# A change to a kernel

A Trainium2 kernel in raw Bass. Each change is traced through the code before it is run; then its result is given, and at the end why.

## The inputs

From the reference program:

~~~python
kernel_name = 'mk_gnn_resnorm_d2_gnn_r32_39ccb6'
~~~

The reference program's inputs, by name, type and shape:

~~~text
x: float32 [50000, 128]
src: int32 [25000]
dst: int32 [25000]
edge_attr_64: float32 [25000, 64]
L0_gnn_Wq: float32 [128, 128]
L0_gnn_bq: float32 [128]
L0_gnn_Wk: float32 [128, 128]
L0_gnn_bk: float32 [128]
L0_gnn_Wv: float32 [128, 128]
L0_gnn_bv: float32 [128]
L0_gnn_Wb: float32 [64, 1]
L0_gnn_bb: float32 [1]
L0_gnn_Wo: float32 [128, 128]
L0_gnn_bo: float32 [128]
L1_gnn_W: float32 [128, 128]
L1_gnn_a: float32 [256, 1]
~~~

## The kernel

This version passes the check below. Parts that the changes do not touch are left out, as marked.

~~~python
import concourse.bass as bass
from concourse import mybir
from contextlib import ExitStack
def gnn_kernel(nc, x, src, dst, edge_attr, Wq, bq, Wk, bk, Wv, bv, Wb, bb, Wo, bo, W1, a1, out):
    fp32 = mybir.dt.float32
    i32 = mybir.dt.int32
    bf16 = mybir.dt.bfloat16
    ALU = mybir.AluOpType
    ACT = mybir.ActivationFunctionType
    AX = mybir.AxisListType.X
    P = 128
    N, D = x.shape
    NE = src.shape[0]
    ED = edge_attr.shape[1]
    H = 8
    HD = D // H
    G = 4
    TILES = -(-NE // (P * G)) * G
    GROUPS = TILES // G
    EP = P * TILES
    ROW = TILES + 1
    LASTROW = NE - (P - 1) * TILES
    ROWS = N // P // (GROUPS - 1)
    MAIN = P * ROWS * (GROUPS - 1)
    REST = (N - MAIN) // ROWS
    assert REST * ROWS == N - MAIN and REST <= P and 0 < LASTROW <= TILES
    GW = G * D
    BW = ROWS * D
    DH = D + 1
    EPS = 1e-5
    BIG = 1e30
    SKIP = 1e5
    SLOPE = 0.2
    LEAD = 6
    AHEAD = 6
    FIRST = 2 - AHEAD
    XS, XD, XDT, YB, NI, NX, NO, SB, XI = 4, 8, 2, 4, 3, 3, 2, 7, 4
    NA = 5
    PAIR = G // 2
    FIX_ROWS = 6
    SOURCES = 20
    PACED = 3
    NEAR = 6
    EB = 7
    assert GROUPS % EB == 0
    CAPS = ((0, 12), (12, 24), (24, 36), (36, 42), (42, 48), (48, GROUPS))
    FIX = GROUPS - 4
    def late(k):
        return k > 0 and k % 2 == 0
    LATE = [k for k in range(GROUPS) if late(k)]
    x1_all = nc.dram_tensor("x1_all", (N + P * ROW, D), fp32).ap()
    x1d_rows = x1_all[N:N + P * ROW, :]
    dst_pad = nc.dram_tensor("dst_pad", (EP + 2,), i32)
    src_t = nc.dram_tensor("src_t", (TILES * P,), fp32)
    agg_rows = nc.dram_tensor("agg_rows", (P * TILES, D), fp32).ap()
    def edge_group(a, g):
        return a.rearrange("(p t) d -> p (t d)", p=P)[:, g * GW:(g + 1) * GW]
    def node_chunk(a, k):
        if k == 0:
            return a[MAIN:N, :].rearrange("(p r) d -> p (r d)", r=ROWS)
        return a[0:MAIN, :].rearrange("(p k) d -> p (k d)", p=P)[:, (k - 1) * BW:k * BW]
    def parts(k):
        return REST if k == 0 else P
    def spans(k):
        return ((0, REST // 16 * 16), (REST // 16 * 16, REST)) if k == 0 else ((0, P),)
    def landed(k, ring):
        return 16 * sum(len(spans(j)) for j in range(k % ring, k + 1, ring))
    END = GROUPS - 1
    TAIL = END - 2
    BASE = GROUPS - 3
    HEAD = 8
    def edge(g):
        return 0 <= g < GROUPS
    def batch(b):
        return edge(b) or edge(b + AHEAD)
    def nth(b):
        return b + AHEAD + 1
    with ExitStack() as ctx:
        def sb(name, shape, dt=fp32):
            return ctx.enter_context(nc.sbuf_tensor(name, shape, dt))
        def sem(name):
            return ctx.enter_context(nc.semaphore(name))
        def sems(name, ring):
            return [sem(f"{name}{u}") for u in range(ring)]
        psum = ctx.enter_context(nc.psum_tensor("psum", [P, 8 * 512], fp32))
        bank = [psum[:, i * 512:(i + 1) * 512] for i in range(8)]
# ... lines 87 to 89 left out
        def phase1(width):
            lo = taken[0]
            taken[0] += width
            assert taken[0] <= TILES * DH
            return h_res[:, lo:taken[0]]
        def ring(n, width):
            return phase1(n * width).rearrange("p (u w) -> p u w", u=n)
        def early(*shape):
            width = 1
            for n in shape:
                width *= n
            flat = phase1(width)
            return flat if len(shape) == 1 else flat.rearrange("p (a b) -> p a b", a=shape[0])
        ident = sb("ident", [P, P])
        ident_inv = sb("ident_inv", [P, P])
# ... lines 105 to 154 left out
        node_in = sb("node_in", [P, NI, BW])
        node_out = sb("node_out", [P, NO, BW])
        NR = G + ROWS
# ... lines 158 to 164 left out
        ratio = sb("ratio", [P, GROUPS, ROWS])
# ... lines 166 to 197 left out
        xa, agg = src_b[:, 0:2, :], src_b[:, 2:2 + NA, :]
        lead_min = logit[:, TILES:TILES + 1]
# ... lines 200 to 208 left out
        ident_last = diag
# ... lines 210 to 242 left out
        x1_T, x1_turned, h_mm, h_kept = sem("x1_T"), sem("x1_turned"), sem("h_mm"), sem("h_kept")
        x1d_read, dots_done = sems("x1d_read", XI), sem("dots_done")
        last_applied = sem("last_applied")
        late_loaded, late_applied, late_stored = sems("late_loaded", NI), sem("late_applied"), sems("late_stored", NO)
        last_x1, s_src_done = sem("last_x1"), sem("s_src_done")
        min_col, spread_pe, spread_dve = sem("min_col"), sem("spread_pe"), sem("spread_dve")
# ... lines 249 to 255 left out
        e_y, e_stats, e_var, e_log, e_rstd, e_shift, e_applied = (
            sem("e_y"), sem("e_stats"), sem("e_var"), sem("e_log"), sem("e_rstd"), sem("e_shift"), sem("e_applied"))
        scat_head, scat_rest = sems("scat_head", YB), sems("scat_rest", YB)
        f_dve, f_pe, f_act, f_scat = sem("f_dve"), sem("f_pe"), sem("f_act"), sem("f_scat")
        lead, tail = slice(0, BASE * G), slice(BASE * G, TILES)
        block = ctx.enter_context(nc.Block(no_gpsimd_drain=True))
        def wait(eng, s, value):
            if value > 0:
                eng.wait_ge(s, value)
        def tile(a, t):
            return a[:, t * D:(t + 1) * D]
        def five(a):
            return a.rearrange("p (h t) -> p h t", t=G + 1)
        def slot(a, t):
            return five(a)[:, :, t]
        def last_bank(t):
            return 3 if t < G // 2 else 5
        def back_again(g):
            return 16 * len(range(g % XI, GROUPS, XI)) + 32 * use(g, XI)
        def use(k, ring):
            return k // ring + 1
        def ring_done(eng, ring_sems, count, each):
            for u, s in enumerate(ring_sems):
                uses = len(range(u, count, len(ring_sems)))
                eng.wait_ge(s, 16 * each * uses)
        def nodes_landed(eng):
            for k in range(GROUPS - NX, GROUPS):
                eng.wait_ge(x1_stored[k % NX], landed(k, NX))
        ON_TIME = [k for k in range(GROUPS) if not late(k)]
        def out_no(k):
            return sum(1 for j in ON_TIME if j < k)
        def out_count(o):
            return 16 * sum(len(spans(ON_TIME[i])) for i in range(o % NO, o + 1, NO))
        def out_landed(u):
            return out_count(max(range(u, len(ON_TIME), NO)))
        class Chain:
            def __init__(self, eng, s):
                self.eng, self.sem, self.k = eng, s, 0
            def put(self, ins):
                ins.then_inc(self.sem, 1)
                self.k += 1
                return self.k
            def link(self, ins):
                self.eng.wait_ge(self.sem, self.put(ins))
        def load_sources(sp, r):
            sp.dma_start(src_b[:, r % SB, :],
                         src_t[r * GW:(r + 1) * GW].rearrange("(a w) -> a w", a=1).to_broadcast([P, GW]))\
                .then_inc(src_in[r % SB], 16)
        def load_x1d(sp, g, landed):
            sp.dma_start(x1d_in[:, g % XI, :], edge_group(x1d_rows, g)).then_inc(landed[g % XI], 16)
        @block.sync
        def _(sp):
# ... lines 308 to 326 left out
            def move_nodes(to, of, k, done):
                for lo, hi in spans(k):
                    sp.dma_start(to[lo:hi, :], of[lo:hi, :]).then_inc(done, 16)
            def load_nodes(k):
                wait(sp, x1_applied, k - NI + 1)
                move_nodes(node_in[0:parts(k), k % NI, :], node_chunk(x, k), k, node_loaded[k % NI])
            load_nodes(0)
# ... lines 334 to 346 left out
            def load_attributes(b):
                cols = slice(b * EB * G * ED, (b + 1) * EB * G * ED)
                to = edge_in[:, b % 2, :]
                rows = edge_attr[0:(P - 1) * TILES, :].rearrange("(p t) e -> p (t e)", t=TILES)
                sp.dma_start(to[0:112, :], rows[0:112, cols]).then_inc(attr_in[b % 2], 16)
                sp.dma_start(to[112:P - 1, :], rows[112:P - 1, cols]).then_inc(attr_in[b % 2], 16)
                width = min(cols.stop, LASTROW * ED) - cols.start
                if width > 0:
                    last_row = edge_attr[(P - 1) * TILES:NE, :].rearrange("(p t) e -> p (t e)", p=1)
                    sp.dma_start(to[P - 1:P, 0:width], last_row[:, cols.start:cols.start + width])\
                        .then_inc(attr_in[b % 2], 16)
            def load_late(j):
                sp.dma_start(node_in[:, j % NI, :], node_chunk(x1_all, LATE[j])).then_inc(late_loaded[j % NI], 16)
            load_attributes(0)
            for s in range(FIRST, GROUPS + 4):
# ... lines 362 to 400 left out
            for s in range(GROUPS + 2):
# ... lines 402 to 405 left out
                if XI <= s < GROUPS:
                    sp.wait_ge(dots_done, s - XI + 1)
                    load_x1d(sp, s, x1d_read)
                j = s // 2 - 1
                if s % 2 == 0 and 0 <= j < len(LATE):
                    sp.wait_ge(late_applied, 2 * (j + 1))
                    sp.dma_start(node_chunk(out, LATE[j]), node_out[:, j % NO, :]).then_inc(late_stored[j % NO], 16)
                    if j + NI < len(LATE):
                        load_late(j + NI)
            def half_group(half):
                return slice(half * PAIR * D, (half + 1) * PAIR * D)
            def store_sums(g, halves=(0, 1)):
                sp.wait_ge(r_chain, (g + 1) * G)
                for half in halves:
                    cols = half_group(half)
                    sp.dma_start(edge_group(agg_rows, g)[:, cols], agg[:, g % NA, cols]).then_inc(agg_stored[g % NA], 16)
            def load_back(g, halves=(0, 1)):
                wait(sp, e_y, g - XI)
                for half in halves:
                    cols = half_group(half)
                    sp.dma_start(x1d_in[:, g % XI, cols], edge_group(x1d_rows, g)[:, cols]).then_inc(x1d_read[g % XI], 16)
            sp.wait_ge(dots_done, GROUPS)
            sp.wait_ge(last_x1, 16)
            for g in range(PACED + 5):
                if g == XI:
                    sp.wait_ge(first_var, G)
                load_back(g)
# ... lines 433 to 435 left out
            for k in range(PACED, GROUPS - 5):
                for half, scattered in enumerate((scat_head, scat_rest)):
                    sp.wait_ge(scattered[k % YB], use(k, YB) * 16 * PAIR)
                    load_back(k + 5, (half,))
                    store_sums(k + 2, (half,))
# ... lines 441 to 448 left out
        def _(pool):
# ... lines 450 to 468 left out
            def gather(to, table, idx):
                return pool.indirect_dma_start(out=to, out_offset=None, in_=table,
                                               in_offset=bass.IndirectOffsetOnAxis(ap=idx, axis=0))
            last_node = pool.to_reg(N - 1)
            def scatter(table, rows, idx):
                return pool.indirect_dma_start(out=table, out_offset=bass.IndirectOffsetOnAxis(ap=idx, axis=0),
                                               in_=rows, in_offset=None, bounds_check=last_node, oob_is_err=False)
            def columns(tab, g):
                return [tab[:, g * G + t:g * G + t + 1] for t in range(G)]
            pool.wait_ge(src_list, 48)
            for g in range(GROUPS):
                if g == FIX:
                    gather(xf[:, :], x, carry_idx[:, 0:1]).then_inc(fix_got, 16)
                wait(pool, xs_T, g - XS + 1)
                for t, idx in enumerate(columns(src_tab, g)):
                    gather(tile(xs[:, g % XS, :], t), x, idx).then_inc(got_src[g % XS], 16)
# ... lines 485 to 503 left out
            for g in range(GROUPS):
                pool.wait_ge(row_done, g + 1)
                wait(pool, x1_T, g - XS + 1)
                for t, idx in enumerate(columns(row_tab, g)):
                    gather(tile(xs[:, g % XS, :], t), x1_all, idx)\
                        .then_inc(last_x1 if g == END and t == G - 1 else got_x1[g % XS], 16)
            for u in range(NO):
                pool.wait_ge(out_stored[u], out_landed(u))
            ring_done(pool, late_stored, len(LATE), 1)
            for g in range(GROUPS):
                if g == END:
                    ring_done(pool, agg_stored, GROUPS, 2)
                    gather(part[:, :], agg_rows, part_idx[:, 0:1]).then_inc(part_got, 16)
                for t, idx in enumerate(columns(at_last, g)):
                    if g == 0:
                        pool.wait_ge(first_applied, t + 1)
                    elif g <= 2 and t < G - 1:
                        pool.wait_ge(first_applied, G + (g - 1) * (G - 1) + t + 1)
                    elif t == (G - 1 if g <= 2 else 0):
                        pool.wait_ge(e_applied, g)
                    scatter(out, tile(yb[:, g % YB, :], t), idx).then_inc((scat_head if t < PAIR else scat_rest)[g % YB], 16)
            pool.wait_ge(f_act, 3)
            scatter(out, total[:, :], carry_idx[:, 1:2]).then_inc(f_scat, 16)
        @block.tensor
        def _(pe):
            mm, tr = nc.tensor.matmul, nc.tensor.transpose
            def add_bias(to, k):
                mm(to, ones_bf[:, :], bias_parts[:, k, :].unsqueeze(1).to_broadcast([96, G, D]),
                   start=True, stop=False)
            def turn_dst(g):
                pe.wait_ge(got_dst[g % XD], use(g, XD) * 16 * G)
                for t in range(G):
                    last = tr(bank[1][:, t * P:(t + 1) * P], tile(xd[:, g % XD, :], t), ident[:, :])
                last.then_inc(xd_T, 1)
            def turn_src(g):
                pe.wait_ge(got_src[g % XS], use(g, XS) * 16 * G)
                for t in range(G):
                    last = tr(bank[0][:, t * P:(t + 1) * P], tile(xs[:, g % XS, :], t), ident[:, :])
                last.then_inc(xs_T, 1)
            def keys(g):
                pe.wait_ge(xd_turned, g + 1)
                mm(bank[3], wk[:, :], xdT[:, g % XDT, :], start=True, stop=True).then_inc(k_mm, 1)
            def queries_of(g):
                pe.wait_ge(xs_turned, g + 1)
                mm(bank[2], wq[:, :], xsT[:, g % 2, :], start=True, stop=True).then_inc(q_mm, 1)
            def values(g):
                wait(pe, hv_done, g)
                add_bias(bank[5], 0)
                for t in range(G):
                    last = mm(tile(bank[5], t), tile(xdT[:, g % XDT, :], t), wv[:, :], start=False, stop=t == G - 1)
                last.then_inc(v_mm, 1)
            def scores(g):
                pe.wait_ge(prod_done, g + 1)
                for t in range(G):
                    last = mm(bank[4][:, t * H:(t + 1) * H], tile(prodT[:, g % 2, :], t), head_sel[:, :],
                              start=True, stop=True)
                last.then_inc(s_mm, 1)
            def turn_weighted(g):
                pe.wait_ge(hv_done, g + 1)
                for t in range(G):
                    last = tr(bank[7][:, t * P:(t + 1) * P], tile(hv[:, g % 2, :], t), ident[:, :])
                last.then_inc(hv_T, 1)
            def outputs(g):
                wait(pe, y_done, g)
                if g == 0:
                    pe.wait_ge(prep_dve, 1)
                    pe.wait_ge(prep_act, 3)
                add_bias(bank[6], 1)
                pe.wait_ge(hv_turned, g + 1)
                for t in range(G):
                    last = mm(tile(bank[6], t), tile(hT[:, g % 2, :], t), wo[:, :], start=False, stop=t == G - 1)
                last.then_inc(o_mm, 1)
            def rows_first(to, g, tiles):
                lo, hi = tiles.start * D, tiles.stop * D
                mm(to[:, lo:hi], ones_bf[:, :], bias_parts[:, 1, :].unsqueeze(1).to_broadcast([96, len(tiles), D]),
                   start=True, stop=False)
                mm(to[:, lo:hi], ident[:, :], xd[:, g % XD, lo:hi], start=False, stop=False)
            def add_outputs(to, g, tiles, stop):
                for t in tiles:
                    last = mm(tile(to, t), tile(hT[:, g % 2, :], t), wo[:, :], start=False, stop=t == stop)
                return last
            def rows_of(r):
                wait(pe, row_done, r)
                for t in range(G):
                    to = psum[:, (t // 2) * 512 + (t % 2) * 256:(t // 2) * 512 + (t % 2) * 256 + ROW + 1]
                    lhs = reach[:, r % 2, t * P:(t + 1) * P]
                    mm(to, lhs, diff_high[:, :], start=True, stop=False)
                    last = mm(to, lhs, diff_low[:, :], start=False, stop=True)
                last.then_inc(rows_mm, 1)
# ... lines 593 to 597 left out
            mm(bank[7][:, 3 * P:3 * P + D], a_wide[:, 0, :], w1T[:, :], start=True, stop=True)
            mm(bank[7][:, P + D:P + D + 1], w1T[:, :], a_col[:, 0:1], start=True, stop=True).then_inc(prep_pe, 1)
            for s in range(TAIL):
                turn_dst(s)
# ... lines 602 to 641 left out
            mm(bank[0][:, 0:P], ones_bf[:, :], bias_parts[:, 0, :], start=True, stop=False)
            mm(bank[0][:, 0:P], xfT[:, :], wv[:, :], start=False, stop=True).then_inc(fix_pe, 1)
            pe.wait_ge(sum_done, GROUPS)
            tr(bank[2][0:H, P:2 * P], slot(run_sum[:, END, :], G), ident[:, :]).then_inc(fix_pe, 1)
# ... lines 646 to 661 left out
            pe.wait_ge(fix_act, 4)
            mm(bank[7][:, 0:P], hfT[:, :], wo[:, :], start=False, stop=True).then_inc(fix_pe, 1)
            for r in range(LEAD):
                rows_of(r)
            for s in range(GROUPS):
# ... lines 667 to 674 left out
                if s < END:
                    pe.wait_ge(got_x1[s % XS], use(s, XS) * 16 * G)
                    for t in range(G):
                        last = tr(bank[2 + s % 2][:, t * P:(t + 1) * P], tile(xs[:, s % XS, :], t), ident[:, :])
                    last.then_inc(x1_T, 1)
                if s + LEAD < GROUPS:
                    rows_of(s + LEAD)
            pe.wait_ge(h_kept, END)
            mm(bank[6][:, 0:P], ones[:, :], diag[:, :], start=True, stop=True)
            pe.wait_ge(min_col, 2)
            tr(bank[2][0:1, 0:P], min_p[:, :], ident[:, :]).then_inc(spread_pe, 1)
            pe.wait_ge(spread_dve, 1)
            mm(bank[3][:, 0:1], ones[0:1, :], min_all[:, :], start=True, stop=True).then_inc(spread_pe, 1)
            pe.wait_ge(spread_dve, 2)
            pe.wait_ge(fall_done_p, 1)
            mm(bank[6][:, P:P + 1], sum_wide[:, :], fall_p[:, :], start=True, stop=True).then_inc(spread_pe, 1)
            for g in range(1, GROUPS):
                b = bank[g % 4]
                pe.wait_ge(x1d_read[g % XI], back_again(g))
                mm(b, ident[:, :], x1d_in[:, g % XI, :], start=True, stop=False)
                pe.wait_ge(r_chain, (g + 1) * G)
                if g == 1:
                    pe.wait_ge(inv_ready, 1)
                mm(b, ident_inv[:, :] if g < BASE else ident_last[:, :], agg[:, g % NA, :], start=False, stop=True).then_inc(e_y, 1)
                if g == 3:
                    for t in range(G):
                        last = tr(bank[7][:, t * P:(t + 1) * P], tile(xs[:, END % XS, :], t), ident[:, :])
                    last
                if g == 5:
                    pe.wait_ge(last_turned, 1)
                    for t in range(G):
                        last = mm(psum[:, 2048 + t * 256:2048 + t * 256 + D], tile(last_xT, t), w1[:, 0:D],
                                  start=True, stop=True)
                    last
            mm(bank[4][:, 0:P], tile(agg[:, END % NA, :], G - 1), ident_last[:, :], start=True, stop=True).then_inc(f_pe, 1)
            pe.wait_ge(f_dve, 1)
            tr(bank[5][:, 0:P], carryT[:, 0:P], ident[:, :]).then_inc(f_pe, 1)
        @block.scalar
        def _(act):
# ... lines 714 to 716 left out
            fn(bo_all, bo_row, ACT.Copy).then_inc(bias_kept, 1)
            def scale_rows(to, rows, n, tiles, scales, biases):
                for r in tiles:
                    kind = dict(func=ACT.Copy) if biases is None else dict(func=ACT.Identity, bias=biases[0:n, r:r + 1])
                    last = fn(tile(to, r), tile(rows, r), scale=scales[0:n, r:r + 1], **kind)
                return last
            HALVES = range(0, ROWS // 2), range(ROWS // 2, ROWS)
            def copy_dst(g):
                act.wait_ge(xd_T, g + 1)
                fn(xdT[:, g % XDT, :], bank[1], ACT.Copy).then_inc(xd_turned, 1)
            def copy_src(g):
                act.wait_ge(xs_T, g + 1)
                fn(xsT[:, g % 2, :], bank[0], ACT.Copy).then_inc(xs_turned, 1)
            def weights(g):
                act.wait_ge(args_done, g + 1)
                fn(e5[:, :, :].rearrange("p k (h t) -> p k h t", t=G + 1)[:, :, :, 1:G + 1], args[:, :, :, :], ACT.Exp)\
                    .then_inc(exp_w, 1)
            def deviations(b):
# ... lines 735 to 746 left out
                fn(rstd[:, nth(b) % 2, :], logs[:, :], ACT.Exp, scale=-0.5).then_inc(rstd_done, 1)
            def out_half(k, half):
                if not edge(k) or late(k):
                    return
                n, o = parts(k), out_no(k)
                if o >= NO:
                    act.wait_ge(out_stored[o % NO], out_count(o - NO))
                scale_rows(node_out[0:n, o % NO, :], node_x1[0:n, k % NX, :], n, HALVES[half], ratio[:, k, :], None)
            def queries(g):
                act.wait_ge(q_mm, g + 1)
                fn(qT[:, 0, :], bank[2], ACT.Identity, bias=bcol[:, 0:1]).then_inc(q_done, 1)
            def apply_rows(g):
                act.wait_ge(shift_done, nth(g))
                if g >= YB:
                    act.wait_ge(x1d_stored[g % YB], use(g - YB, YB) * 16)
                u = nth(g) % 2
                scale_rows(yb[:, g % YB, :], yb[:, g % YB, :], P, range(G), rstd[:, u, :], shift[:, u, :])\
                    .then_inc(y_applied, 1)
            def copy_weighted(g):
                act.wait_ge(hv_T, g + 1)
                fn(hT[:, g % 2, :], bank[7], ACT.Copy).then_inc(hv_turned, 1)
            def apply_nodes(k, rows=range(ROWS)):
                n, u = parts(k), nth(k - AHEAD) % 2
                act.wait_ge(shift_done, nth(k - AHEAD))
                if k >= NX:
                    act.wait_ge(x1_stored[k % NX], landed(k - NX, NX))
                last = scale_rows(node_x1[0:n, k % NX, :], node_in[0:n, k % NI, :], n, rows,
                                  rstd[:, u, G:NR], shift[:, u, G:NR])
                if rows.stop == ROWS:
                    last.then_inc(x1_applied, 1)
# ... lines 777 to 836 left out
            act.wait_ge(shift_done, nth(END - 1))
            act.wait_ge(x1d_stored[(END - 1) % YB], use(END - 1 - YB, YB) * 16)
            scale_rows(yb[:, (END - 1) % YB, :], bank[6], P, range(G), rstd[:, nth(END - 1) % 2, :], shift[:, nth(END - 1) % 2, :])\
                .then_inc(y_applied, 1)
# ... lines 841 to 843 left out
            act.wait_ge(shift_done, nth(END))
            act.wait_ge(x1d_stored[END % YB], use(END - YB, YB) * 16)
            scale_rows(yb[:, END % YB, :], bank[last_bank(0)], P, range(G // 2), rstd[:, nth(END) % 2, :], shift[:, nth(END) % 2, :])\
                .then_inc(last_applied, 1)
# ... lines 848 to 852 left out
            fn(x1f[:, :], bank[7][:, 0:P], ACT.Identity, bias=frs[:, 1:2], scale=frs[:, 0:1]).then_inc(fix_act, 1)
            def weigh(g, tiles=range(G)):
                wait(act, r_chain, (g - 1) * G)
                for t in tiles:
                    i = g * G + t
                    fn(tile(xa[:, g % 2, :], t), h_res[:, i * DH:i * DH + D], ACT.Copy, scale=att[:, i:i + 1])\
                        .then_inc(xa_done, 1)
            for u in range(NO):
                act.wait_ge(out_stored[u], out_landed(u))
            for s in range(GROUPS):
                g = s - 1
                if s < END:
                    act.wait_ge(x1_T, s + 1)
                    fn(xsT[:, s % 2, :], bank[2 + s % 2], ACT.Copy).then_inc(x1_turned, 1)
                if edge(g):
                    act.wait_ge(h_mm, g + 1)
                    pair = 2048 + (g % 2) * 1024
                    fn(h_res[:, g * G * DH:(g + 1) * G * DH].rearrange("p (t d) -> p t d", t=G),
                       psum[:, pair:pair + 1024].rearrange("p (t d) -> p t d", t=G)[:, :, 0:DH], ACT.Copy)\
                        .then_inc(h_kept, 1)
                j = s // 2
                for half in (0, 1) if s == BASE else (s % 2,):
                    if j < len(LATE) and s <= BASE:
                        if j >= NO:
                            act.wait_ge(late_stored[j % NO], use(j - NO, NO) * 16)
                        act.wait_ge(late_loaded[j % NI], use(j, NI) * 16)
                        scale_rows(node_out[:, j % NO, :], node_in[:, j % NI, :], P, HALVES[half], ratio[:, LATE[j], :], None)\
                            .then_inc(late_applied, 1)
                if s == BASE + 1:
                    act.wait_ge(min_col, 1)
                    fn(att[:, lead], logit[:, lead], ACT.Exp, bias=lead_min, scale=-1.0, accum_out=exp_lead[:, :])\
                        .then_inc(exp_done, 1)
                    act.wait_ge(exp_done, 1)
                    weigh(0)
            weigh(1, range(G - 1))
            act.wait_ge(min_col, 2)
            fn(att[:, tail], logit[:, tail], ACT.Exp, bias=min_p[:, :], scale=-1.0, accum_out=exp_tail[:, :])
            fn(fold_p[:, :], lead_min, ACT.Exp, bias=min_p[:, :], scale=-1.0).then_inc(exp_done, 1)
            weigh(1, range(G - 1, G))
            act.wait_ge(spread_pe, 2)
            fn(fall_p[:, :], bank[3][:, 0:1], ACT.Exp, bias=max_p[:, :]).then_inc(fall_done_p, 1)
            weigh(2)
            act.wait_ge(scale_done, 1)
            fn(ident_inv[:, :], ident[:, :], ACT.Copy, scale=scale_lead[:, :]).then_inc(inv_ready, 1)
            for t in range(G):
                act.wait_ge(first_var, t + 1)
# ... lines 899 to 901 left out
                act.wait_ge(first_shift_done, t + 1)
                scale_rows(yb[:, 0, :], yb[:, 0, :], P, range(t, t + 1), rstd[:, 0, :], shift[:, 0, :]).then_inc(first_applied, 1)
            for s in range(1, GROUPS):
                if edge(s + 2) and s > NEAR:
                    weigh(s + 2)
                act.wait_ge(e_var, s)
                fn(logs[:, 0:G], nmv[:, s % 2, :, 1], ACT.Ln, bias=eps_cols[:, 0:1]).then_inc(e_log, 1)
                act.wait_ge(e_log, s)
                fn(rstd[:, s % 2, 0:G], logs[:, 0:G], ACT.Exp, scale=-0.5).then_inc(e_rstd, 1)
                act.wait_ge(e_shift, s)
                if s >= YB:
                    act.wait_ge(scat_head[s % YB], use(s - YB, YB) * 16 * PAIR)
                    act.wait_ge(scat_rest[s % YB], use(s - YB, YB) * 16 * PAIR)
                if s <= 2:
                    for t in range(G - 1):
                        scale_rows(yb[:, s % YB, :], bank[s % 4], P, range(t, t + 1), rstd[:, s % 2, :], shift[:, s % 2, :])\
                            .then_inc(first_applied, 1)
                rest = range(G - 1, G) if s <= 2 else range(G)
                scale_rows(yb[:, s % YB, :], bank[s % 4], P, rest, rstd[:, s % 2, :], shift[:, s % 2, :])\
                    .then_inc(e_applied, 1)
                if s <= NEAR:
                    weigh(s + 2)
                if s == 4:
                    fn(last_xT, bank[7], ACT.Copy).then_inc(last_turned, 1)
                if s == 6:
                    fn(h_res[:, END * G * DH:GROUPS * G * DH].rearrange("p (t d) -> p t d", t=G)[:, :, 0:D],
                       psum[:, 2048:3072].rearrange("p (t d) -> p t d", t=G)[:, :, 0:D], ACT.Copy)
# ... lines 929 to 935 left out
        def _(dve):
# ... lines 937 to 952 left out
            def split_biases():
                c.link(v.tensor_copy(bias_high[:, :, :], bias_rows[:, :, :]))
                v.tensor_copy(bias_parts[0:1, :, :], bias_high[0:1, :, :])
                c.link(v.tensor_tensor(bias_rest[:, :, :], bias_rows[:, :, :], bias_high[:, :, :], ALU.subtract))
                c.link(v.tensor_copy(bias_mid[:, :, :], bias_rest[:, :, :]))
                v.tensor_copy(bias_parts[32:33, :, :], bias_mid[32:33, :, :])
                v.tensor_tensor(bias_parts[64:65, :, :], bias_rest[64:65, :, :], bias_mid[64:65, :, :], ALU.subtract)\
                    .then_inc(prep_dve, 1)
            def widen():
                dve.wait_ge(consts_in, 16 * 11)
                for c2 in range(2):
                    last = v.tensor_copy(a_wide[:, c2, :], a_col[:, c2:c2 + 1].to_broadcast([P, P]))
                last.then_inc(prep_dve, 1)
# ... lines 966 to 979 left out
            def keep_w1():
                v.tensor_copy(v_dst[:, :], bank[7][:, P:P + D])
                v.tensor_copy(v_src[:, :], bank[7][:, 3 * P:3 * P + D])
                v.tensor_copy(w1[:, D:DH], bank[7][:, P + D:P + D + 1]).then_inc(prep_dve, 1)
# ... lines 984 to 1030 left out
            def attr_count(b):
                return sum(16 * (2 + (j * EB * G < LASTROW)) for j in range(b % 2, b + 1, 2))
            def per_head(a):
                return a.rearrange("p (t h) -> p h t", t=G)
            def reach_of(r):
                dve.wait_ge(src_in[r % SB], use(r, SB) * 16)
                v.tensor_scalar(reach[:, r % 2, :], src_b[:, r % SB, :], thr[:, :], None, ALU.is_ge)
            def rows_at(r):
                u, cols = r % 2, slice(r * G, (r + 1) * G)
                dve.wait_ge(rows_mm, r + 1)
                pair = psum[:, 0:1024].rearrange("p (t w) -> p t w", t=G)
                v.tensor_tensor(row_of[:, u, 0, :], pair[:, :, ROW], src_less[:, cols], ALU.add)
                for t in range(G):
                    last = v.scalar_tensor_tensor(out=match[:, t, :], in0=pair[:, t, 0:ROW],
                                                  scalar=src_up[:, r * G + t:r * G + t + 1], op0=ALU.is_equal,
                                                  in1=place[:, :], op1=ALU.mult, accum_out=found[:, u, t:t + 1])
                last.then_inc(found_done, 1)
                dve.wait_ge(found_done, r + 1)
                c.link(v.tensor_tensor(row_of[:, u, 1, :], row_of[:, u, 0, :], found[:, u, :], ALU.add))
                c.link(v.scalar_tensor_tensor(row_of[:, u, 2, :], found[:, u, :], 0.0, row_of[:, u, 1, :],
                                              ALU.is_gt, ALU.mult))
                v.tensor_tensor(row_tab[:, cols], row_of[:, u, 2, :], src_f[:, cols], ALU.add).then_inc(row_done, 1)
            def attr_products(g):
                b = g // EB
                if g % EB == 0:
                    dve.wait_ge(attr_in[b % 2], attr_count(b))
                lo = (g % EB) * G * ED
                v.tensor_tensor(edge_mul[:, :].rearrange("p (t e) -> p t e", t=G),
                                edge_in[:, b % 2, lo:lo + G * ED].rearrange("p (t e) -> p t e", t=G),
                                wb_row[:, :].unsqueeze(1).to_broadcast([P, G, ED]), ALU.mult).then_inc(attr_mul, 1)
            def attr_sums(g):
                dve.wait_ge(attr_mul, g + 1)
                v.tensor_reduce(edge_bias[:, g % 4, :], edge_mul[:, :].rearrange("p (t e) -> p t e", t=G), AX,
                                ALU.add)
            def products(g):
                dve.wait_ge(q_done, g + 1)
                dve.wait_ge(k_mm, g + 1)
                v.scalar_tensor_tensor(prodT[:, g % 2, :], bank[3], bcol[:, 1:2], qT[:, 0, :], ALU.add, ALU.mult)\
                    .then_inc(prod_done, 1)
            def score_rows(g):
                dve.wait_ge(s_mm, g + 1)
                v.scalar_tensor_tensor(five(z5[:, 1, :])[:, :, 1:G + 1], per_head(bank[4][:, 0:G * H]), bb_col[:, :],
                                       edge_bias[:, g % 4, :].unsqueeze(1).to_broadcast([P, H, G]),
                                       ALU.add, ALU.add).then_inc(score_done, 1)
            def carry_max(g):
                v.tensor_copy(slot(z5[:, 1, :], 0), slot(run_max[:, g - 1, :], G))
            def maxima(g):
                dve.wait_ge(score_done, g + 1)
                v.tensor_tensor_scan(run_max[:, g, :], pen5[:, g, :], z5[:, 1, :], -BIG, ALU.add, ALU.max)\
                    .then_inc(max_done, 1)
            def exp_args(g):
                dve.wait_ge(max_done, g + 1)
                v.tensor_tensor(five(z5[:, 0, :])[:, :, 1:G + 1], five(run_max[:, g, :])[:, :, 0:G],
                                five(pen5[:, g, :])[:, :, 1:G + 1], ALU.add).then_inc(fall_done, 1)
                dve.wait_ge(fall_done, g + 1)
                v.tensor_tensor(args[:, :, :, :],
                                z5[:, :, :].rearrange("p k (h t) -> p k h t", t=G + 1)[:, :, :, 1:G + 1],
                                five(run_max[:, g, :])[:, :, 1:G + 1].unsqueeze(1).to_broadcast([P, 2, H, G]),
                                ALU.subtract).then_inc(args_done, 1)
            def carry_sum(g):
                v.tensor_copy(slot(e5[:, 1, :], 0), slot(run_sum[:, g - 1, :], G))
            def sums(g):
                dve.wait_ge(exp_w, g + 1)
                v.tensor_tensor_scan(run_sum[:, g, :], e5[:, 0, :], e5[:, 1, :], 0.0, ALU.mult, ALU.add)\
                    .then_inc(sum_done, 1)
                dve.wait_ge(sum_done, g + 1)
                v.reciprocal(inv[:, :, :], five(run_sum[:, g, :])[:, :, 1:G + 1]).then_inc(inv_done, 1)
            def shares(g):
                dve.wait_ge(inv_done, g + 1)
                v.tensor_tensor(per_head(share[:, :]), five(run_sum[:, g, :])[:, :, 1:G + 1], inv[:, :, :], ALU.mult)\
                    .then_inc(share_done, 1)
                dve.wait_ge(v_mm, g + 1)
                dve.wait_ge(share_done, g + 1)
                v.tensor_tensor(hv[:, g % 2, :].rearrange("p (q c) -> p q c", c=HD),
                                bank[5].rearrange("p (q c) -> p q c", c=HD),
                                share[:, :].unsqueeze(2).to_broadcast([P, G * H, HD]), ALU.mult).then_inc(hv_done, 1)
            def add_rows(g):
                dve.wait_ge(o_mm, g + 1)
                if g >= YB:
                    dve.wait_ge(x1d_stored[g % YB], use(g - YB, YB) * 16)
                v.tensor_tensor(yb[:, g % YB, :], xd[:, g % XD, :], bank[6], ALU.add).then_inc(y_done, 1)
            def row_moments(g):
                if g >= END - 1:
                    dve.wait_ge(o_mm, g + 1)
                else:
                    dve.wait_ge(y_done, g + 1)
                for t in range(G):
                    rows = yb[:, g % YB, :] if g < END - 1 else bank[6] if g < END else bank[last_bank(t)]
                    last = v.bn_stats(nst[:, t, :], tile(rows, t))
                last.then_inc(y_stats, 1)
            def bias_nodes(k):
                n = parts(k)
                rows = node_in[0:n, k % NI, :].rearrange("p (r d) -> p r d", r=ROWS)
                dve.wait_ge(bias_kept, 1)
                dve.wait_ge(node_loaded[k % NI], landed(k, NI))
                v.tensor_tensor(rows, rows, bo_all[0:n, :].unsqueeze(1).to_broadcast([n, ROWS, D]), ALU.add)\
                    .then_inc(node_biased, 1)
            def node_moments(k):
                n = parts(k)
                dve.wait_ge(node_biased, k + 1)
                for r in range(ROWS):
                    last = v.bn_stats(nst[0:n, G + r, :], tile(node_in[0:n, k % NI, :], r))
                last.then_inc(node_stats, 1)
# ... lines 1134 to 1148 left out
            def shifts(b):
                k, u = b + AHEAD, nth(b) % 2
                dve.wait_ge(rstd_done, nth(b))
                width = NR if edge(k) else G
                if edge(k):
                    v.tensor_tensor(ratio[:, k, :], rstd[:, u, NR:NR + ROWS], dev[:, u, :], ALU.mult)
                if b >= TAIL:
                    v.scalar_tensor_tensor(shift[:, u, 0:G], nmv[:, b % 2, :, 0], -1.0, rstd[:, u, 0:G], ALU.mult, ALU.mult)\
                        .then_inc(shift_done, 1)
                else:
                    v.scalar_tensor_tensor(shift[:, u, 0:width], spread[:, 0, 0:width], -0.5, rstd[:, u, 0:width],
                                           ALU.mult, ALU.mult).then_inc(shift_done, 1)
            def row_variances(b):
                dve.wait_ge(y_stats, b + 1)
                for t in range(G):
                    last = v.bn_aggr(nmv[:, b % 2, t, :], nst[:, t, :])
                last.then_inc(var_done, 1)
# ... lines 1166 to 1298 left out
            dve.wait_ge(shift_done, nth(END))
            dve.wait_ge(x1d_stored[END % YB], use(END - YB, YB) * 16)
            for t in range(G // 2, G):
                u = nth(END) % 2
# ... lines 1303 to 1307 left out
            for r in range(LEAD):
                rows_at(r)
                reach_of(r + 2)
            def dots_of(g):
                dve.wait_ge(x1d_read[g % XI], use(g, XI) * 16)
                wait(dve, dots_done, g)
                for t in range(G):
                    last = v.tensor_tensor_reduce(out=dots[:, t * D:(t + 1) * D], in0=tile(x1d_in[:, g % XI, :], t),
                                                  in1=v_dst[:, :], scale=1.0, scalar=0.0, op0=ALU.mult, op1=ALU.add,
                                                  accum_out=s_dst[:, g * G + t:g * G + t + 1])
                last.then_inc(dots_done, 1)
            for s in range(GROUPS):
                dots_of(s)
                if s + LEAD < GROUPS:
                    rows_at(s + LEAD)
                if s + LEAD + 2 < GROUPS:
                    reach_of(s + LEAD + 2)
            s_src = h_res[:, :].rearrange("p (t d) -> p t d", d=DH)[:, :, D]
            def logits(cols, least):
                c.link(v.tensor_tensor(logit[:, cols], s_src[:, cols], s_dst[:, cols], ALU.add))
                c.link(v.scalar_tensor_tensor(logit2[:, cols], logit[:, cols], SLOPE, logit[:, cols], ALU.mult, ALU.max))
                c.link(v.scalar_tensor_tensor(logit[:, cols], logit2[:, cols], -1.0, pen_pad[:, cols], ALU.mult, ALU.add))
                return v.tensor_reduce(least, logit[:, cols.start:max(cols.stop, TILES + 1) if cols.start else cols.stop],
                                       AX, ALU.min)
            def running(g, t):
                dve.wait_ge(xa_done, g * G + (t if g == 0 else G - 1) + 1)
                wait(dve, r_chain, g * G + t)
                if t == 0 and g >= NA:
                    dve.wait_ge(agg_stored[g % NA], use(g - NA, NA) * 32)
                    wait(dve, e_y, g - NA)
                prev = tile(agg[:, g % NA, :], t - 1) if t else tile(agg[:, (g - 1) % NA, :], G - 1)
                v.scalar_tensor_tensor(tile(agg[:, g % NA, :], t), prev, same_prev[:, g * G + t:g * G + t + 1],
                                       tile(xa[:, g % 2, :], t), ALU.mult, ALU.add).then_inc(r_chain, 1)
            def shift_of(i):
                dve.wait_ge(e_rstd, i)
                if i == 2:
                    dve.wait_ge(first_applied, G)
                wait(dve, e_applied, i - 2)
                v.scalar_tensor_tensor(shift[:, i % 2, 0:G], nmv[:, i % 2, :, 0], -1.0, rstd[:, i % 2, 0:G],
                                       ALU.mult, ALU.mult).then_inc(e_shift, 1)
            def moments(b, between=None):
                dve.wait_ge(e_y, b)
                wait(dve, e_var, b - 1)
                for t in range(G):
                    if t == G // 2 and between is not None:
                        between()
                    last = v.bn_stats(nst[:, t, :], tile(bank[b % 4], t))
                last.then_inc(e_stats, 1)
            def aggregates(b):
                dve.wait_ge(e_stats, b)
                if b == 2:
                    dve.wait_ge(first_shift_done, G)
                wait(dve, e_shift, b - 2)
                wait(dve, e_rstd, b - 2)
                for t in range(G):
                    last = v.bn_aggr(nmv[:, b % 2, t, :], nst[:, t, :])
                last.then_inc(e_var, 1)
            def first_rows(t):
                wait(dve, r_chain, t + 1)
                c.link(v.scalar_tensor_tensor(tile(yb[:, 0, :], t), tile(agg[:, 0, :], t), scale_lead[:, :],
                                              tile(x1d_in[:, 0, :], t), ALU.mult, ALU.add))
            def first_moments(t):
                c.link(v.bn_stats(nst[:, t, :], tile(yb[:, 0, :], t)))
                v.bn_aggr(nmv[:, 0, t, :], nst[:, t, :]).then_inc(first_var, 1)
            def first_shift(t):
                dve.wait_ge(first_rstd, t + 1)
                v.scalar_tensor_tensor(shift[:, 0, t:t + 1], nmv[:, 0, t:t + 1, 0], -1.0, rstd[:, 0, t:t + 1],
                                       ALU.mult, ALU.mult).then_inc(first_shift_done, 1)
            v.memset(agg[:, NA - 1, (G - 1) * D:G * D], 0.0)
            dve.wait_ge(h_kept, BASE)
            logits(lead, lead_min).then_inc(min_col, 1)
            running(0, 0)
            dve.wait_ge(got_x1[END % XS], use(END, XS) * 16 * G - 16)
            for t in range(G):
                if t == G - 1:
                    dve.wait_ge(last_x1, 16)
                i = END * G + t
                last = v.tensor_tensor_reduce(out=dots[:, t * D:(t + 1) * D], in0=tile(xs[:, END % XS, :], t),
                                              in1=v_src[:, :], scale=1.0, scalar=0.0, op0=ALU.mult, op1=ALU.add,
                                              accum_out=h_res[:, i * DH + D:i * DH + DH])
            last.then_inc(s_src_done, 1)
            dve.wait_ge(s_src_done, 1)
            dve.wait_ge(h_kept, END)
            logits(tail, min_p[:, :]).then_inc(min_col, 1)
            dve.wait_ge(min_col, 2)
            v.tensor_scalar(max_p[:, :], min_p[:, :], -1.0, None, ALU.mult)
            running(0, 1)
            dve.wait_ge(spread_pe, 1)
            v.tensor_reduce(min_all[:, :], bank[2][0:1, 0:P], AX, ALU.min).then_inc(spread_dve, 1)
            dve.wait_ge(exp_done, 2)
            v.scalar_tensor_tensor(sum_wide[:, :], exp_lead[:, :].to_broadcast([P, P]), fold_p[:, :],
                                   exp_tail[:, :].to_broadcast([P, P]), ALU.mult, ALU.add).then_inc(spread_dve, 1)
            running(0, 2)
            running(0, 3)
            dve.wait_ge(fall_done_p, 1)
            c.link(v.tensor_tensor(fall_fold[:, :], fall_p[:, :], fold_p[:, :], ALU.mult))
            running(1, 0)
            dve.wait_ge(spread_pe, 3)
            c.link(v.reciprocal(inv_sum[:, :], bank[6][:, P:P + 1]))
            v.tensor_tensor(scale_lead[:, :], fall_fold[:, :], inv_sum[:, :], ALU.mult).then_inc(scale_done, 1)
            dve.wait_ge(x1d_read[0], back_again(0))
            dve.wait_ge(scale_done, 1)
            for t in range(G):
                first_rows(t)
                if t > 0:
                    first_shift(t - 1)
                first_moments(t)
                if t < G - 1:
                    running(1, t + 1)
            moments(1, lambda: first_shift(G - 1))
            aggregates(1)
            running(2, 0)
            running(2, 1)
            shift_of(1)
            for s in range(2, NEAR + 1):
                running(s, 2)
                running(s, 3)
                moments(s)
# ... lines 1426 to 1432 left out
                if s == 3:
                    v.tensor_copy(chunkrow[:, :], bank[6][:, 0:P])
                    v.tensor_scalar(ident_last[:, :], ident[:, :], part_scale[:, :], None, ALU.mult).then_inc(inv_ready, 1)
                    c.link(v.tensor_tensor(same_prev[:, BASE * G:BASE * G + 1], same_prev[:, BASE * G:BASE * G + 1],
                                           fold_p[:, :], ALU.mult))
# ... lines 1438 to 1463 left out
_INS = ["x", "src", "dst", "edge_attr_64", "L0_gnn_Wq", "L0_gnn_bq", "L0_gnn_Wk", "L0_gnn_bk", "L0_gnn_Wv",
        "L0_gnn_bv", "L0_gnn_Wb", "L0_gnn_bb", "L0_gnn_Wo", "L0_gnn_bo", "L1_gnn_W", "L1_gnn_a"]
def kernel(**inputs):
# ... lines 1467 to 1472 left out
    for name in _INS:
        a = np.ascontiguousarray(inputs[name])
        arrays[f"in_{name}"] = a
        args.append(nc.dram_tensor(f"in_{name}", a.shape, mb.dt.from_np(a.dtype), kind="ExternalInput").ap())
    args.append(nc.dram_tensor("out_dram", inputs["x"].shape, mb.dt.float32, kind="ExternalOutput").ap())
# ... lines 1478 to 1480 left out
~~~

## The check

Each version is built for the chip and then run in the instruction-level simulator with its race detector on. The run must end, and the outputs must be finite and agree with the reference within bounds. A version can fail by a data race, a semaphore race, a deadlock, NaN or inf, wrong values, a read of memory that it has not written, or a refusal by the build. The simulator fills memory that was never written with NaN and refuses most reads of bytes that still belong to an earlier tile. The race detector takes semaphore waits and drains, with what follows from them, as order. Queue order serves between TensorE's matmuls and transposes, except in the row-tile case below; on another engine it does not order a compute instruction's write after an earlier compute instruction's read, whatever the distance. It also counts as data races, when nothing orders them, two engines on one PSUM bank and 32-partition quadrant, reads included; two matmuls from different row tiles of one tiling mode into one bank and quadrant; and two Pool instructions in which different Q7 cores both read or both write the same 16 partitions, the cores being counted from each operand's start partition. A wait on an engine's compute instruction covers its earlier compute instructions. Most reads of SBUF or PSUM bytes last written under another tensor's name are refused, padding included.

## Change 1, to the kernel above

~~~diff
--- before.py
+++ after.py
@@ -41,6 +41,7 @@
     SOURCES = 20
     PACED = 3
     NEAR = 6
+    BY_TILE = 4
     EB = 7
     assert GROUPS % EB == 0
     CAPS = ((0, 12), (12, 24), (24, 36), (36, 42), (42, 48), (48, GROUPS))
@@ -420,7 +421,7 @@
                     cols = half_group(half)
                     sp.dma_start(edge_group(agg_rows, g)[:, cols], agg[:, g % NA, cols]).then_inc(agg_stored[g % NA], 16)
             def load_back(g, halves=(0, 1)):
-                wait(sp, e_y, g - XI)
+                wait(sp, e_y, 2 * (g - XI))
                 for half in halves:
                     cols = half_group(half)
                     sp.dma_start(x1d_in[:, g % XI, cols], edge_group(x1d_rows, g)[:, cols]).then_inc(x1d_read[g % XI], 16)
@@ -517,9 +518,9 @@
                 for t, idx in enumerate(columns(at_last, g)):
                     if g == 0:
                         pool.wait_ge(first_applied, t + 1)
-                    elif g <= 2 and t < G - 1:
+                    elif g <= BY_TILE and t < G - 1:
                         pool.wait_ge(first_applied, G + (g - 1) * (G - 1) + t + 1)
-                    elif t == (G - 1 if g <= 2 else 0):
+                    elif t == (G - 1 if g <= BY_TILE else 0):
                         pool.wait_ge(e_applied, g)
                     scatter(out, tile(yb[:, g % YB, :], t), idx).then_inc((scat_head if t < PAIR else scat_rest)[g % YB], 16)
             pool.wait_ge(f_act, 3)
@@ -695,7 +696,10 @@
                 pe.wait_ge(r_chain, (g + 1) * G)
                 if g == 1:
                     pe.wait_ge(inv_ready, 1)
-                mm(b, ident_inv[:, :] if g < BASE else ident_last[:, :], agg[:, g % NA, :], start=False, stop=True).then_inc(e_y, 1)
+                for half in range(2):
+                    cols = slice(half * PAIR * D, (half + 1) * PAIR * D)
+                    mm(b[:, cols], ident_inv[:, :] if g < BASE else ident_last[:, :], agg[:, g % NA, cols],
+                       start=False, stop=True).then_inc(e_y, 1)
                 if g == 3:
                     for t in range(G):
                         last = tr(bank[7][:, t * P:(t + 1) * P], tile(xs[:, END % XS, :], t), ident[:, :])
@@ -912,11 +916,11 @@
                 if s >= YB:
                     act.wait_ge(scat_head[s % YB], use(s - YB, YB) * 16 * PAIR)
                     act.wait_ge(scat_rest[s % YB], use(s - YB, YB) * 16 * PAIR)
-                if s <= 2:
+                if s <= BY_TILE:
                     for t in range(G - 1):
                         scale_rows(yb[:, s % YB, :], bank[s % 4], P, range(t, t + 1), rstd[:, s % 2, :], shift[:, s % 2, :])\
                             .then_inc(first_applied, 1)
-                rest = range(G - 1, G) if s <= 2 else range(G)
+                rest = range(G - 1, G) if s <= BY_TILE else range(G)
                 scale_rows(yb[:, s % YB, :], bank[s % 4], P, rest, rstd[:, s % 2, :], shift[:, s % 2, :])\
                     .then_inc(e_applied, 1)
                 if s <= NEAR:
@@ -1334,7 +1338,7 @@
                 wait(dve, r_chain, g * G + t)
                 if t == 0 and g >= NA:
                     dve.wait_ge(agg_stored[g % NA], use(g - NA, NA) * 32)
-                    wait(dve, e_y, g - NA)
+                    wait(dve, e_y, 2 * (g - NA))
                 prev = tile(agg[:, g % NA, :], t - 1) if t else tile(agg[:, (g - 1) % NA, :], G - 1)
                 v.scalar_tensor_tensor(tile(agg[:, g % NA, :], t), prev, same_prev[:, g * G + t:g * G + t + 1],
                                        tile(xa[:, g % 2, :], t), ALU.mult, ALU.add).then_inc(r_chain, 1)
@@ -1346,11 +1350,13 @@
                 v.scalar_tensor_tensor(shift[:, i % 2, 0:G], nmv[:, i % 2, :, 0], -1.0, rstd[:, i % 2, 0:G],
                                        ALU.mult, ALU.mult).then_inc(e_shift, 1)
             def moments(b, between=None):
-                dve.wait_ge(e_y, b)
+                dve.wait_ge(e_y, 2 * b - 1)
                 wait(dve, e_var, b - 1)
                 for t in range(G):
-                    if t == G // 2 and between is not None:
-                        between()
+                    if t == PAIR:
+                        if between is not None:
+                            between()
+                        dve.wait_ge(e_y, 2 * b)
                     last = v.bn_stats(nst[:, t, :], tile(bank[b % 4], t))
                 last.then_inc(e_stats, 1)
             def aggregates(b):
~~~

### Trace

**Step 1. The hunks.**
1. Adds the constant `BY_TILE = 4`.
2. `load_back` on SP now waits `e_y` at `2 * (g - XI)`. It guards slots of `x1d_in`.
3. The Pool scatter loop takes waits on `first_applied` tile by tile for g up to 4 (before, up to 2). It touches `yb` and `out`.
4. The PE aggregate matmul into `bank[g % 4]` is cut into two column halves, each adding 1 to `e_y`.
5. The ACT apply loop uses `first_applied` for s up to 4. `e_applied` still gets 1 per s.
6. `running` on DVE waits `e_y` at `2 * (g - NA)` before it reuses a slot of `agg`.
7. `moments` waits `e_y` at `2 * b - 1`, reads two tiles of `bank[b % 4]`, then waits `2 * b` and reads the other two.

**Step 2. Counts of `e_y` at SP.** The PE loop is `for g in range(1, GROUPS)`, two increments per trip, so group g is complete at 2g. `load_back(5)` refills slot 5 % 4 = 1, last read by the first matmul of g=1. Its wait is 2, which group 1 reaches at its end. `load_back(4)` waits 0 and is skipped by `wait`. Slot 0 was read for group 0 by DVE only, in `first_rows`, so `e_y` did not guard it before either: the old value was 0 too. At g=20 the wait is 32, which is group 16 complete. For g=END it is 2(END-4). The scaling is right.

**Step 3. Counts of `first_applied` and `e_applied`.** Group 0 gives 4 increments. ACT adds three each for s=1..4, reaching 7, 10, 13, 16. Pool asks for `G + (g - 1) * (G - 1) + t + 1`. That is 5, 6, 7 at g=1, then 11, 12, 13 at g=3, and 14, 15, 16 at g=4. Each matches the tile it scatters. The fourth tile waits `e_applied` at g, which ACT gives after its `rest` range. At g=5 the branch returns to `t == 0` with `e_applied` 5, and `rest` is the whole range there. All increments of `first_applied` come from ACT in order, so no other source can meet a wait.

Can this close a cycle? ACT at s=4 rewrites `yb` slot 0 after `scat_head[0]` and `scat_rest[0]` reach 32. Those are group 0's scatters, which need only `first_applied` 1 to 4. At g=4 Pool waits for 14, given after those scatters. There is no cycle.

**Step 4. Is the split matmul itself legal?** `b` is 512 fp32 columns, one bank. The halves are columns 0:256 and 256:512, and `agg[:, g % NA, cols]` has the same 256 columns. The start is set by `mm(b, ident[:, :], x1d_in[:, g % XI, :], start=True, stop=False)`, which covers the whole bank. Both halves use `start=False`, so each column adds once onto its x1d value. The has_written bits stay set for both halves, since no second start clears them. The values are the same as with one matmul.

**Step 5. Reuse of `agg` in `running`.** For g=5, slot 0 was used for group 0, which PE does not read; `e_y` at 0 is skipped and `agg_stored[0]` at 32 covers the store. At g=6 the wait is 2, which is group 1's second half. At g=20 it is 30, group 15 complete. Both halves' reads of the old slot are covered.

**Step 6. Reuse of `bank[g % 4]`.** At g=5 PE starts bank 1 over group 1. Does the opening matmul come after the ACT read? PE has already waited `r_chain` at 20 in trip g=4. That stands on `running(4, 3)`, which waits `xa_done` at 20, from `weigh(4)`. ACT issues `weigh(4)` at s=2, after the apply of s=1. DVE's `moments(1)` also stands earlier on DVE than `running(4, 3)`. For a later group such as g=20, `weigh(19)` sits at s=17, after the apply of s=16. The new cut leaves this chain whole.

**Step 7. The early read in `moments`.** For b=1 the lines run as follows:
- PE: first half into `b[:, 0:256]`, `.then_inc(e_y, 1)`, so `e_y` is 1. The second half into `b[:, 256:512]` is next on the queue with no wait before it.
- DVE: `dve.wait_ge(e_y, 2 * b - 1)`, that is 1, then `v.bn_stats(nst[:, t, :], tile(bank[b % 4], t))` for t=0 and 1. Only at t=2 does `dve.wait_ge(e_y, 2 * b)` come.

The bytes are disjoint: DVE reads columns 0:256 and PE writes 256:512. Is disjointness enough? `bank[1]` is `psum[:, 512:1024]`, one 2 KiB bank on all 128 partitions. The Trainium skill's page on PSUM says that a TensorE write and a VectorE read of the same bank and quadrant collide even at disjoint columns, and that the guard must be by bank and quadrant. The check counts exactly this pair.

Does another wait put the second half before the DVE read? The wait at 1 is met by the first half, and an increment covers only that instruction and earlier ones. `wait(dve, e_var, b - 1)` is DVE's own. The `between` call waits `first_rstd`, from ACT, and runs after both early reads anyway. `running(1, 3)` earlier waits on `xa_done` and `r_chain`, neither of which depends on the second half. In the other direction, the second half has no wait on DVE's `bn_stats`. So the pair is unordered.

**Step 8. Middle and last trips.** At b=20, `e_y` 39 releases DVE onto bank 0 while the half that gives 40 is next on PE. At b=END the shape is the same. The fault therefore does not hang on special slots; the first trip already has it.

**Step 9. ACT on the same bank.** The apply of s waits `e_shift`, which follows `e_var`, `e_stats` and DVE's wait at `2 * b`. ACT reads only after both halves, so no second pair arises there.

**Step 10. Left-out lines.** Lines 433–435, 441–448, 1426–1432 and 1438–1463 may hold further waits on `e_y`. They are not printed and nothing is rested on them.

**Step 11. Weighing.** The counts of `e_y`, `first_applied` and `e_applied` agree, each column adds once onto its x1d value, and no cycle was found. What remains unordered is the pair of step 7: `bn_stats` of tiles 0 and 1 against PE's second half in the same bank and quadrants. It is present from b=1 and does not depend on timing for a detector that takes semaphore waits and drains, with what follows from them, as order. The forecast is a data race, as a PSUM bank conflict between TensorE and VectorE.

Verdict before the run: it fails with a data race (chance of passing: 3 in 100).

### Result

The version failed with a data race.

~~~text
PsumBankConflict: PSUM bank conflict (core 0): DVE READ(psum) and the earlier PE WRITE(psum) both use PSUM bank 1, partitions 0-31, and nothing orders them: the earlier instruction is PE instruction #2177 and engine DVE is only synchronized with PE instructions through #2176.
Prior Instruction I-6164 :  PE Matmult out=[dt.float32@psum_set+768:[[4096, 128], [1, 256]]] in=[dt.float32@src_b_set+1792:[[3584, 128], [1, 256]], dt.float32@ident_inv_set:[[128, 128], [1, 128]]] start_tensor_calc=False stop_tensor_calc=True tile_size=(128, 128) tile_position=(0, 0)  update:S[e_y]++1
Current Instruction I-13695 : DVE BNStats wait:S[e_y]>=1 out=[dt.float32@nst_set:[[72, 128], [1, 6]]] in=[dt.float32@psum_set+512:[[4096, 128], [1, 128]]] 
~~~

## Why change 1 failed

Another version passed the same check. Against the failing version (the hunks that bear on the fault; 6 others are left out):

~~~diff
--- before.py
+++ after.py
@@ -421,7 +420,7 @@
                     cols = half_group(half)
                     sp.dma_start(edge_group(agg_rows, g)[:, cols], agg[:, g % NA, cols]).then_inc(agg_stored[g % NA], 16)
             def load_back(g, halves=(0, 1)):
-                wait(sp, e_y, 2 * (g - XI))
+                wait(sp, e_y, g - XI)
                 for half in halves:
                     cols = half_group(half)
                     sp.dma_start(x1d_in[:, g % XI, cols], edge_group(x1d_rows, g)[:, cols]).then_inc(x1d_read[g % XI], 16)
@@ -696,10 +695,7 @@
                 pe.wait_ge(r_chain, (g + 1) * G)
                 if g == 1:
                     pe.wait_ge(inv_ready, 1)
-                for half in range(2):
-                    cols = slice(half * PAIR * D, (half + 1) * PAIR * D)
-                    mm(b[:, cols], ident_inv[:, :] if g < BASE else ident_last[:, :], agg[:, g % NA, cols],
-                       start=False, stop=True).then_inc(e_y, 1)
+                mm(b, ident_inv[:, :] if g < BASE else ident_last[:, :], agg[:, g % NA, :], start=False, stop=True).then_inc(e_y, 1)
                 if g == 3:
                     for t in range(G):
                         last = tr(bank[7][:, t * P:(t + 1) * P], tile(xs[:, END % XS, :], t), ident[:, :])
@@ -1338,7 +1329,7 @@
                 wait(dve, r_chain, g * G + t)
                 if t == 0 and g >= NA:
                     dve.wait_ge(agg_stored[g % NA], use(g - NA, NA) * 32)
-                    wait(dve, e_y, 2 * (g - NA))
+                    wait(dve, e_y, g - NA)
                 prev = tile(agg[:, g % NA, :], t - 1) if t else tile(agg[:, (g - 1) % NA, :], G - 1)
                 v.scalar_tensor_tensor(tile(agg[:, g % NA, :], t), prev, same_prev[:, g * G + t:g * G + t + 1],
                                        tile(xa[:, g % 2, :], t), ALU.mult, ALU.add).then_inc(r_chain, 1)
@@ -1350,13 +1341,11 @@
                 v.scalar_tensor_tensor(shift[:, i % 2, 0:G], nmv[:, i % 2, :, 0], -1.0, rstd[:, i % 2, 0:G],
                                        ALU.mult, ALU.mult).then_inc(e_shift, 1)
             def moments(b, between=None):
-                dve.wait_ge(e_y, 2 * b - 1)
+                dve.wait_ge(e_y, b)
                 wait(dve, e_var, b - 1)
                 for t in range(G):
-                    if t == PAIR:
-                        if between is not None:
-                            between()
-                        dve.wait_ge(e_y, 2 * b)
+                    if t == PAIR and between is not None:
+                        between()
                     last = v.bn_stats(nst[:, t, :], tile(bank[b % 4], t))
                 last.then_inc(e_stats, 1)
             def aggregates(b):
~~~

PE's `for half in range(2)` writes `bank[1]` twice for g=1: columns 0:256, then 256:512. Each half adds 1 to `e_y`. DVE's `dve.wait_ge(e_y, 2 * b - 1)` is 1 at b=1, so the first half alone releases `bn_stats` of tile 0.

The message fits. DVE reads `psum_set+512`, 128 columns, with `S[e_y]>=1`. PE #2177 writes `psum_set+768`, 256 columns, which is the second half. DVE is synchronized only through #2176, by the numbers the first half. The wait for `2 * b` comes only at `t == PAIR`, and PE has no wait on DVE between its halves.

The bytes are disjoint, but the deciding rule counts two engines on one PSUM bank and quadrant. It is stated in the check, in the message and on the Trainium skill's PSUM page.

The repair restores one `mm` over all of `b` and `dve.wait_ge(e_y, b)` before any read. That is a cure, since every column is written before DVE starts. The waits in `load_back` and `running` return to the unscaled count to match.

A chip can be harmed too (not run). The PSUM page reports a TensorE write against a VectorE read, disjoint columns included, raising `PSUM_COLLISION`, with colliding reads mostly returning wrong data.

The trace in hindsight. The forecast was right. Step 7 decided it: it set DVE's wait at 1 beside the unguarded second half and applied the bank and quadrant rule to disjoint columns. The message names that pair. Step 8, "At b=20, `e_y` 39 releases DVE", rests on left-out lines: the printed calls of `moments` reach only b=`NEAR`, 6. Step 2 left slot 0 of `x1d_in` at "the old value was 0 too"; the line that closes it is `sp.wait_ge(first_var, G)` at `g == XI`. The printed hunks of the other version do not show the `BY_TILE` lines, so its pass is no shown evidence for step 3's tile-by-tile counts; they rest on the trace. The scaled `e_y` waits themselves were not run to the end.

To carry over. When one PSUM write is split so that another engine can start on the first part, check whether both parts share a bank and quadrant. If they do, the reader must wait for the last write there, or the later write must wait for the reader, however disjoint the columns.
